# A change to a kernel

A Trainium2 kernel in raw Bass for eight cores. Each change is traced through the code before it is run; then its result is given, and at the end why.

## The inputs

From the reference program:

~~~python
kernel_name = 'mk_macaron_d1_jaxref_2048_02b817'
def setup_inputs(seed: int = 0):
    np.random.seed(seed)
    _w = jnp.asarray
    def _L0_attn_setup():
        import jax, jax.numpy as jnp
        import numpy as np
        HIDDEN = 2048
        NUM_HEADS = 16
        HEAD_DIM = 128
        WINDOW = 1024
        ROPE_THETA = 10000.0
        B, L = (1, 4096)
        def _apply_rotary(x, cos, sin):
            d2 = x.shape[-1] // 2
            x1, x2 = (x[..., :d2], x[..., d2:])
            return jnp.concatenate([x1 * cos - x2 * sin, x2 * cos + x1 * sin], axis=-1)
        key = jax.random.key(seed)
        k0, k1, k2, k3, k4 = jax.random.split(key, 5)
        s = 1.0 / np.sqrt(HIDDEN)
        return {'hidden_states': jax.random.normal(k0, (B, L, HIDDEN), dtype=jnp.float32), 'wq': jax.random.normal(k1, (HIDDEN, NUM_HEADS * HEAD_DIM), dtype=jnp.float32) * s, 'wk': jax.random.normal(k2, (HIDDEN, NUM_HEADS * HEAD_DIM), dtype=jnp.float32) * s, 'wv': jax.random.normal(k3, (HIDDEN, NUM_HEADS * HEAD_DIM), dtype=jnp.float32) * s, 'wo': jax.random.normal(k4, (NUM_HEADS * HEAD_DIM, HIDDEN), dtype=jnp.float32) * s}
    _L0_attn_in = _L0_attn_setup()
    def _L0_ffn_setup():
        import jax, jax.numpy as jnp
        import numpy as np
        TOP_K = 2
        SCALING = 32.0 / 16.0
        key = jax.random.key(seed)
        k1, k2, k3, k4 = jax.random.split(key, 4)
        B, S, D = (4, 2048, 2048)
        E, R = (8, 16)
        x = jax.random.normal(k1, (B, S, D), dtype=jnp.float32)
        gate_w = jax.random.normal(k2, (E, D), dtype=jnp.float32) * 0.02
        lora_A = jax.random.normal(k3, (E, R, D), dtype=jnp.float32) * 0.02
        lora_B = jax.random.normal(k4, (E, D, R), dtype=jnp.float32) * 0.02
        return {'x': x, 'gate_w': gate_w, 'lora_A': lora_A, 'lora_B': lora_B}
    _L0_ffn_in = _L0_ffn_setup()
    _d = {
        "L0_attn_hidden_states": _L0_attn_in["hidden_states"],
        "L0_attn_wq": _L0_attn_in["wq"],
        "L0_attn_wk": _L0_attn_in["wk"],
        "L0_attn_wv": _L0_attn_in["wv"],
        "L0_attn_wo": _L0_attn_in["wo"],
        "L0_ffn_gate_w": _L0_ffn_in["gate_w"],
        "L0_ffn_lora_A": _L0_ffn_in["lora_A"],
        "L0_ffn_lora_B": _L0_ffn_in["lora_B"],
    }
    _x0 = _d["L0_attn_hidden_states"]
    _d["L0_attn_hidden_states"] = jax.random.normal(jax.random.fold_in(jax.random.key(seed), 1), (4, 4096, 2048), dtype=_x0.dtype)
    del _x0
    return _d
~~~

## The kernel

This version passes the check below. Parts that the changes do not touch are left out, as marked.

~~~python
import numpy as np
import ml_dtypes
import concourse.bass as bass
import concourse.mybir as mybir
from concourse.bass_utils import run_bass_kernel_spmd
from concourse.bass import AP
from collections import namedtuple
from contextlib import ExitStack
F32 = mybir.dt.float32
BF16 = mybir.dt.bfloat16
U8 = mybir.dt.uint8
U32 = mybir.dt.uint32
AX = mybir.AxisListType.X
ALU = mybir.AluOpType
AF = mybir.ActivationFunctionType
BSZ, SEQ, D = 4, 4096, 2048
NH, HD, WIN = 16, 128, 1024
NCH = 16
SCALE_Q = float(128.0 ** -0.5)
NEG = -1.0e30
ER = 128
GAW = 8 + ER
G = 5
RING = 16
PTB = 6
PTW = 1152
KTB = 11
MAXT, MAXQ = 22, 18
Role = namedtuple("Role", "NT OFF NQ")
ROLES = (Role(18, 0, 18), Role(22, 8, 14))
FIRST = (0, 18)
def own_rows(core):
    r = core % 2
    return core // 2, FIRST[r] * 128, ROLES[r].NQ * 128
def bf(x):
    return np.asarray(x, dtype=ml_dtypes.bfloat16)
def _rope_columns(positions, ntiles):
    inv = 1.0 / (10000.0 ** (np.arange(0, HD, 2, dtype=np.float64) / HD))
    fr = inv[:, None] * np.asarray(positions, np.float64)[None, :]
    c, s = np.cos(fr), np.sin(fr)
    t = lambda v: v.reshape(128, ntiles, 128).transpose(1, 0, 2)
    return np.concatenate([t(np.concatenate([c, c])), t(np.concatenate([s, -s]))], axis=2)
def _host_prepare(x, wq, wk, wv, wo, gate_w, lora_A, lora_B):
# ... lines 44 to 58 left out
    for b in range(BSZ):
        for r in range(2):
            R = ROLES[r]
# ... lines 62 to 68 left out
SEMS = (
# ... lines 70 to 88 left out
class Kern:
    def __init__(self, nc, ctx):
        self.nc = nc
        dt = lambda n, s, d, k: nc.dram_tensor(n, s, d, kind=k).ap()
# ... lines 93 to 114 left out
        sb = lambda n, s, d: ctx.enter_context(nc.sbuf_tensor(n, s, d))
# ... lines 116 to 140 left out
        self.xw = [self.w1[:, 20480 + 4096 * j:24576 + 4096 * j].bitcast(F32) for j in range(3)]
        self.pT = [v(PTW * j, PTW) for j in range(PTB)]
        self.p = [v(20480, 1024), v(21504, 1024), v(6912, 1024)]
        self.xk = [self.xu[0][:, 512 * j:512 * j + 512].bitcast(BF16) for j in range(2)]
        self.xv = [self.xu[0][:, 1024 + 512 * j:1536 + 512 * j].bitcast(BF16) for j in range(2)]
        self.wqs = [self.xu[0][:], self.xu[1][:], v(12288, 4096).bitcast(F32)]
        self.q2T = [v(7936 + 512 * j, 512) for j in range(2)]
        self.o1T = [v(8960 + 512 * j, 512) for j in range(2)]
        self.ys = [v(7936 + 1024 * j, 1024).bitcast(F32) for j in range(2)]
        self.yl = self.ys + [v(20480 + 1024 * j, 1024).bitcast(F32) for j in range(2)]
        self.yl += [v(1024 * j, 1024).bitcast(F32) for j in range(4)]
        self.unTB = [v(10240, 2048), v(12288, 2048), self.xu[1][:, 1024:2048].bitcast(BF16)]
        self.oT = self.unTB[0:2]
        self.qT = [v(14336 + 1024 * j, 1024) for j in range(2)]
        self.q_sb = [v(16384 + 512 * j, 512) for j in range(2)]
        self.qt = [v(9984, 256), v(17408, 256), v(17664, 256)]
        self.x3 = v(16384, 2048)
        self.x3T = v(18432, 2048)
        self.o_sb = [v(22528 + 512 * j, 512) for j in range(3)]
        self.eps = sb("eps_sb", [128, 1], F32)
        self.stat = two("stat", [128, 24], F32)
        self.mv = two("mv", [128, 2], F32)
        self.lnv = two("lnv", [128, 1], F32)
        self.warm = sb("warm", [128, 1], F32)
        self.rstd = two("rstd", [128, 1], F32)
        self.nmr = sb("nmr", [128, 1], F32)
        self.top = sb("top", [128, 8], F32)
        self.nt0 = sb("nt0", [128, 1], F32)
        self.gden = sb("gden", [128, 1], F32)
        self.grd = sb("grd", [128, 1], F32)
        self.p8 = sb("p8", [128, 8], F32)
        self.pm8 = sb("pm8", [128, 8], F32)
        self.g_sb = sb("g_sb", [128, GAW], F32)
        self.ch = sb("ch", [128, ER], BF16)
        self.chT = sb("chT", [128, 128], BF16)
        self.nm = sb("nm", [128, 4], F32)
        self.sums = sb("sums", [128, 16], F32)
        self.rcp = sb("rcp", [128, 16], F32)
        self.ps = ctx.enter_context(nc.psum_tensor("ps_all", [128, 4096], F32))
        self.S = Sems(*[ctx.enter_context(nc.semaphore(n)) for n in SEMS])
        S = self.S
        self.ld_x = (S.ld_x0, S.ld_x1)
        self.ld_xw = (S.ld_x2, S.ld_x3, S.ld_x4)
        self.ld_wv = (S.ld_wv0, S.ld_wv1, S.ld_wv2, S.ld_wv3)
        self.ld_wk = (S.ld_wk0, S.ld_wk1, S.ld_wk2, S.ld_wk3)
        self.ld_wq = (S.ld_wq0, S.ld_wq1, S.ld_wq2)
        self.cast_q = (S.cast_qa, S.cast_qd)
        self.ld_wo = (S.ld_wo0, S.ld_wo1, S.ld_wo2, S.ld_wo3)
        self.ld_un = (S.ld_un0, S.ld_un1, S.ld_un2)
        self.ld_u = (S.ld_u0, S.ld_u1)
        self.ld_k = (S.ld_k0, S.ld_k1, S.ld_k2, S.ld_k3)
        self.ld_v = (S.ld_v0, S.ld_v1, S.ld_v2, S.ld_v3)
        self.st_k = (S.st_k0, S.st_k1, S.st_k2)
        self.st_v = (S.st_v0, S.st_v1, S.st_v2, S.st_v3)
        self.sf_k = (S.sf_k0, S.sf_k1, S.sf_k2)
        self.sf_v = (S.sf_v0, S.sf_v1, S.sf_v2, S.sf_v3, S.sf_v4, S.sf_v5, S.sf_v6, S.sf_v7)
        self.sf_un = (S.sf_un0, S.sf_un1, S.sf_un2, S.sf_un3, S.sf_un4)
        self.ld_c = (S.ld_c0, S.ld_c1)
        self.st_un = (S.st_un0, S.st_un1, S.st_un2, S.st_un3, S.st_un4)
        self.st_y = (S.st_y0, S.st_y1)
        self.st_q = (S.st_q0, S.st_q1)
        self.ld_qs = (S.ld_qs0, S.ld_qs1)
        self.ld_os = (S.ld_os0, S.ld_os1)
        self.st_o = (S.st_o0, S.st_o1)
        self.ld_kt = (S.ld_kt0, S.ld_kt1)
        self.ld_qt = (S.ld_qt0, S.ld_qt1, S.ld_qt2)
    def x(self, f):
        return self.xw[f - 2] if 2 <= f < G else self.xu[f % 2][:]
    def x_landed(self, e, f):
        if 2 <= f < G:
            e.wait_ge(self.ld_xw[f - 2], 16)
        elif f < 2:
            e.wait_ge(self.ld_x[f], 16)
        else:
            e.wait_ge(self.ld_x[f % 2], 16 * (f // 2 - 1 + f % 2))
    def bank(self, b, c0=0, c1=512):
        return self.ps[:, b * 512 + c0:b * 512 + c1]
    def keys(self, beside, m, n, h):
        if m not in beside:
            return self.ring_k(m, n, h)
        a = self.xk[beside.index(m)][:, h * 128:h * 128 + 128]
        return AP(a.tensor, a.offset, [list(a.ap[0]), [1024, n], [1, 128]])
    def values(self, beside, m, h):
        if m not in beside:
            return self.ring_v(m, h)
        return self.xv[beside.index(m)][:, h * 128:h * 128 + 128]
    def ring_k(self, m, n, h):
        a = self.w2[:, (m % RING) * 1024 + h * 128:(m % RING) * 1024 + h * 128 + 128]
        return AP(a.tensor, a.offset, [list(a.ap[0]), [1024, n], [1, 128]])
    def ring_v(self, m, h):
        o = (RING + m % RING) * 1024 + h * 128
        return self.w2[:, o:o + 128]
    def w(self, t, qd, c):
        return t[:, qd * 8192 + c * 512:qd * 8192 + c * 512 + 512]
class Count:
    def __init__(self, sem):
        self.sem, self.n = sem, 0
    def inc(self, inst):
        self.n += 1
        inst.then_inc(self.sem, 1)
    def last(self, e):
        e.wait_ge(self.sem, self.n)
VSTAGES = (
    ((), ((0, 0),), (), ()),
    ((), ((1, 0),), ((0, 1),), ()),
    (((1, 1),), ((2, 0),), ((2, 1),), ((0, 2), (1, 2))),
    (((2, 2),), ((3, 0),), ((3, 1),), ((3, 2), (0, 3))),
    (((1, 3),), ((4, 0), (2, 3), (4, 1)), ((3, 3),), ((4, 2), (4, 3))),
)
VFIRST = tuple(u for stage in VSTAGES for place in stage for u in place)
def k_order(t, qd):
    return G * qd + t if t < G else 4 * t + qd
def k_before(t, qd):
    return (t - 1, qd) if t else (G - 1, qd - 1)
def k_unit(R, t, qd):
    if t < G:
        return 4 * G + k_order(t, qd)
    if t < R.NT - 4:
        return 8 * t + qd
    return 8 * (R.NT - 4) + 4 * (t - (R.NT - 4)) + qd
def v_unit(R, t, qd):
    if t < G:
        return VFIRST.index((t, qd))
    if t < R.NT - 4:
        return 8 * t + 4 + qd
    return 8 * (R.NT - 4) + 16 + 4 * qd + (t - (R.NT - 4))
def v_order(R, t, qd):
    if t < G:
        return VFIRST.index((t, qd))
    if t < R.NT - 4:
        return 4 * t + qd
    return 4 * (R.NT - 4) + 4 * qd + (t - (R.NT - 4))
def gate_bank(f):
    return 5 if f < G else 6
def kv_bank(r):
    return r % 3 if r < 4 * G else (0, 1, 2, 5)[r % 4]
def count(n, d, k):
    return len(range(d, n, k))
def k_stored(e, K, d, n):
    own = count(4 * G, d, 3)
    e.wait_ge(K.sf_k[d], 16 * min(n, own))
    if n > own:
        e.wait_ge(K.st_k[d], 16 * (n - own))
def v_stored(e, K, d, n):
    for b in (d, d + 4):
        e.wait_ge(K.sf_v[b], 16 * count(4 * G, b, 8))
    if n > G:
        e.wait_ge(K.st_v[d], 16 * (n - G))
def c_stored(e, K, R, n):
    own = max(0, G - R.OFF)
    if own:
        e.wait_ge(K.S.sf_c, 16 * min(n, own))
    if n > own:
        e.wait_ge(K.S.st_c, 16 * (n - own))
def un_stored(e, K, R, f):
    n = len([j for j in range(R.OFF, f + 1) if j % G == f % G])
    own = 1 if f % G >= R.OFF else 0
    if n and own:
        e.wait_ge(K.sf_un[f % G], 16)
    if n > own:
        e.wait_ge(K.st_un[f % G], 16 * (n - own))
def tx(f):
    return 2 * f if f in (0, G) else 2 * f - 1
def tu(R, f):
    return 2 * f + 1 if f in (G - 1, R.NT - 1) else 2 * f + 2
def ln1(f):
    return 2 * f if f else 1
def ln2(R, f):
    return 2 * f + 3 if f < R.NT - 1 else 2 * R.NT
def masked(R, a):
    b1 = max(0, min(a, R.NQ) - max(0, 8 - R.OFF))
    b2 = max(0, a - R.NQ - max(0, 8 - R.OFF))
    return 8 * (b1 + b2)
def y_place(K, R, n):
    j, s = divmod(n, 4)
    if j < R.NQ - 2:
        return K.ys[s % 2], n // 2
    if j == R.NQ - 2:
        return K.yl[s], n // 2 if s < 2 else 0
    return K.yl[4 + s], 0
def tile_of(R, a):
    ph, i = divmod(a, R.NQ)
    e = i + R.OFF
    full = e >= 8
    kv = list(range(e - 7, e + 1)) if full else list(range(0, e + 1))
    return ph, e, kv, full
def last_use(R, m):
    ph, t = divmod(m, R.NT)
    return ph * R.NQ + min(t + 8, R.NT - 1) - R.OFF
def p_by_dve(R, n):
    return n < 8 * R.NQ and n % 2 == 1
def p_evicted(e, K, R, n):
    d = len([m for m in range(n + 1) if p_by_dve(R, m)])
    if n + 1 > d:
        e.wait_ge(K.S.p_eva, n + 1 - d)
    if d:
        e.wait_ge(K.S.p_evd, d)
def o_left(e, K, quad):
    e.wait_ge(K.S.ot_ev, quad + 1)
def pe_gate(e, K, F, bank, xnT):
    S = K.S
    for c in range(NCH):
        i = e.matmul(K.bank(bank, 0, GAW), xnT[:, c * 128:(c + 1) * 128],
                     K.gA_sb[:, c * GAW:(c + 1) * GAW], start=(c == 0), stop=(c == NCH - 1))
    i.then_inc(S.g_mm, 1)
def pe_c(e, K, F, bank):
    S = K.S
    e.wait_ge(S.g_ch, F + 1)
    e.matmul(K.bank(bank, 256, 384), K.ch[:], K.id_sb[:],
             start=True, stop=True).then_inc(S.c_mm, 1)
def pe_y(e, K, s, bank):
    e.matmul(K.bank(bank), K.chT[:], K.bs_sb[:, s * 512:(s + 1) * 512],
             start=True, stop=True).then_inc(K.S.y_mm, 1)
def pe_gate_a(e, K, f):
    S = K.S
    e.wait_ge(S.ld_ga, 16)
    e.wait_ge(S.x_ev, 4 * tx(f) + 4)
    if f < G and f >= 1:
        e.wait_ge(S.g_ch, f)
    if f >= G:
        e.wait_ge(S.y_add, 4 * f)
    pe_gate(e, K, f, gate_bank(f), K.xnT)
def pe_c_a(e, K, f):
    if 1 <= f < G:
        e.wait_ge(K.S.c_ev, f)
    pe_c(e, K, f, gate_bank(f))
def pe_t(e, K, n, half, src, ln):
    S = K.S
    e.wait_ge(S.ln_ap, ln)
    for m in range(4 * n + 2 * half, 4 * n + 2 * half + 2):
        if m >= 2:
            e.wait_ge(S.x_ev, m - 1)
        for c in range(4):
            o = (4 * (m - 4 * n) + c) * 128
            i = e.matmul(K.bank(3 + m % 2, c * 128, c * 128 + 128), src[:, o:o + 128], K.id_sb[:],
                         start=True, stop=True)
        i.then_inc(S.x_mm, 1)
def pe_tx(e, K, f, half):
    pe_t(e, K, tx(f), half, K.xn[0], ln1(f))
def pe_tu(e, K, R, f, half):
    if f >= G:
        last = k_unit(R, f - G, 3) if f < 2 * G else v_unit(R, f - G, 3)
        e.wait_ge(K.S.kv_mm, last + 1)
    pe_t(e, K, tu(R, f), half, K.xn[1], ln2(R, f))
def pe_ya(e, K, f, s):
    S = K.S
    if s == 0:
        e.wait_ge(S.ld_bs, 16)
        e.wait_ge(S.c_ev, f + 1)
        if f >= 1:
            e.wait_ge(S.y_add, 4 * f)
    if s >= 2:
        e.wait_ge(S.y_add, 4 * f + s - 1)
    pe_y(e, K, s, 7 - s % 2)
def pe_unit_free(e, K, R, r, t):
    S = K.S
    e.wait_ge(S.x_ev, 4 * tu(R, t) + 4)
    if 3 <= r < 4 * G + 2:
        e.wait_ge(S.kv_ev, r - 2 if r < 4 * G else r - 1)
    elif r >= 4 * G + 2:
        e.wait_ge(S.kv_ev, r - 3)
def pe_k(e, K, R, t, qd):
    r = k_unit(R, t, qd)
    if t == 0:
        e.wait_ge(K.ld_wk[qd], 64)
    pe_unit_free(e, K, R, r, t)
    for n in range(4 * NCH):
        hh, c = divmod(n, NCH)
        i = e.matmul(K.bank(kv_bank(r), hh * 128, hh * 128 + 128),
                     K.w(K.w1, qd, c)[:, hh * 128:hh * 128 + 128],
                     K.unT[t % G][:, c * 128:(c + 1) * 128], start=(c == 0), stop=(c == NCH - 1))
    i.then_inc(K.S.kv_mm, 1)
def pe_v(e, K, R, t, qd, c0=0, c1=NCH):
    if t == 0 and c0 == 0:
        e.wait_ge(K.ld_wv[qd], 64)
    r = v_unit(R, t, qd)
    if c0 == 0:
        pe_unit_free(e, K, R, r, t)
    for c in range(c0, c1):
        i = e.matmul(K.bank(kv_bank(r)), K.unT[t % G][:, c * 128:(c + 1) * 128], K.w(K.w2, qd, c),
                     start=(c == 0), stop=(c == NCH - 1))
    if c1 == NCH:
        i.then_inc(K.S.kv_mm, 1)
def pe_phase_a(e, K, R):
    S = K.S
    e.wait_ge(S.ld_id, 16)
    for half in range(2):
        pe_tx(e, K, 0, half)
    pe_gate_a(e, K, 0)
    pe_c_a(e, K, 0)
    pe_ya(e, K, 0, 0)
    pe_ya(e, K, 0, 1)
    for half in range(2):
        pe_tx(e, K, 1, half)
    pe_ya(e, K, 0, 2)
    pe_ya(e, K, 0, 3)
    pe_gate_a(e, K, 1)
    for d in range(G):
        f, (u, v, w, z) = d + 1, VSTAGES[d]
        if f < G:
            pe_c_a(e, K, f)
        pe_tu(e, K, R, d, 0)
        for t, qd in u:
            pe_v(e, K, R, t, qd)
        pe_tu(e, K, R, d, 1)
        if f < G:
            pe_ya(e, K, f, 0)
            pe_ya(e, K, f, 1)
        for t, qd in v:
            pe_v(e, K, R, t, qd)
        if f < G:
            pe_ya(e, K, f, 2)
        if f + 1 < G:
            pe_tx(e, K, f + 1, 0)
        if f < G:
            pe_ya(e, K, f, 3)
        if f + 1 < G:
            pe_tx(e, K, f + 1, 1)
        for t, qd in w:
            pe_v(e, K, R, t, qd, 0, 6)
        if f + 1 < G:
            pe_gate_a(e, K, f + 1)
        for t, qd in w:
            pe_v(e, K, R, t, qd, 6, NCH)
        for t, qd in z:
            pe_v(e, K, R, t, qd)
    for half in range(2):
        pe_tx(e, K, G, half)
    for qd in range(4):
        f = G + qd // 2
        for t in range(G):
            if qd % 2 == 0 and t == 0:
                pe_gate_a(e, K, f)
            if qd % 2 == 0 and t == 1:
                pe_c_a(e, K, f)
            if qd % 2 == 0 and t >= 2:
                pe_ya(e, K, f, t - 2)
            pe_k(e, K, R, t, qd)
            if qd % 2 == 0 and t == 4:
                pe_ya(e, K, f, 3)
            if qd == 1 and t in (0, 1):
                pe_tx(e, K, G + 1, t)
            if qd == 3 and t in (1, 2):
                pe_tu(e, K, R, G, t - 1)
            if qd == 3 and t in (3, 4):
                pe_tx(e, K, G + 2, t - 3)
    for t in range(G, R.NT):
        f = t + 2
        if f < R.NT:
            pe_gate_a(e, K, f)
        pe_k(e, K, R, t, 0)
        if f < R.NT:
            pe_c_a(e, K, f)
        if t + 1 < R.NT:
            pe_tu(e, K, R, t + 1, 0)
        for qd in range(1, 4):
            pe_k(e, K, R, t, qd)
            if qd == 1 and t + 1 < R.NT:
                pe_tu(e, K, R, t + 1, 1)
            if qd >= 2 and f + 1 < R.NT:
                pe_tx(e, K, f + 1, qd - 2)
            if f < R.NT:
                pe_ya(e, K, f, qd - 1)
        if t < R.NT - 4:
            pe_v(e, K, R, t, 0)
        if f < R.NT:
            pe_ya(e, K, f, 3)
        if t < R.NT - 4:
            for qd in range(1, 4):
                pe_v(e, K, R, t, qd)
    for qd in range(4):
        for t in range(R.NT - 4, R.NT):
            pe_v(e, K, R, t, qd)
def q_order(R, i, k):
    if k < 2:
        return 4 * i - 2 + k if i else k
    return 4 * i + k + 2 if i < R.NQ - 1 else 4 * i + k
def q_left(R, j):
    return q_order(R, max(i for i in range(R.NQ) if i % 3 == j), 3) + 1
def pe_q(e, K, R, i, k, c0, c1):
    S = K.S
# ... lines 522 to 536 left out
def region_free(e, K, R, n):
    e.wait_ge(K.S.a_exp, min(n, 16 * R.NQ))
def region(K, n):
    return K.ps[:, (n % 2) * 1024:(n % 2) * 1024 + 1024]
def beside_p(K, R, j, n):
    c0 = 512 if j < R.NQ - 1 else 0
    return region(K, n + 1)[:, c0:1024]
def pe_scores(e, K, R, a, h):
    S = K.S
# ... lines 546 to 596 left out
def pe_av(e, K, R, a, pr):
    S = K.S
# ... lines 599 to 608 left out
    for h in (2 * pr, 2 * pr + 1):
# ... lines 610 to 613 left out
        for b in range(len(kv)):
            if full and b == len(kv) - 1:
                e.wait_ge(S.pm, 2 * (masked(R, a) + h + 1))
            x = e.matmul(out, pT[:, b * 128:(b + 1) * 128], K.values(beside, base + kv[b], h),
                         start=(b == 0), stop=(not full and b == len(kv) - 1))
        if full:
            x = e.matmul(out, pT[:, 1024:1152], K.ring_v(base + et - 8, h),
                         start=False, stop=True)
    x.then_inc(S.av_mm, 1)
def pe_p(e, K, R, n):
    S = K.S
    if not 0 <= n < 16 * R.NQ:
        return
    e.wait_ge(S.a_exp, n + 1)
    out, p = region(K, n)[:, 0:512].bitcast(BF16), K.p[n % 3]
    for b in range(len(tile_of(R, n // 8)[2])):
        m = e.transpose(out[:, b * 128:(b + 1) * 128], p[:, b * 128:(b + 1) * 128], K.id_sb[:])
    m.then_inc(S.p_mm, 1)
def pe_ot(e, K, R, quad, n):
    S = K.S
    if quad < 0:
        return
    e.wait_ge(S.av_ev, quad + 1)
    region_free(e, K, R, n)
    out, o = region(K, n + 1)[:, 512:1024].bitcast(BF16), K.o_sb[quad % 3]
    for b in range(4):
        m = e.transpose(out[:, b * 128:(b + 1) * 128], o[:, b * 128:(b + 1) * 128], K.id_sb[:])
    m.then_inc(S.ot_mm, 1)
def pe_phase_b1(e, K, R):
    S = K.S
# ... lines 644 to 648 left out
    for a in range(R.NQ):
        q = a + 1 < R.NQ
        for h in range(8):
# ... lines 652 to 658 left out
            if q:
                pe_q(e, K, R, a + 1 - h // 4, h // 2, c1, c2)
            if not q and h < 2:
                pe_q(e, K, R, a, h + 2, 0, 64)
            if h in (1, 3) and a >= 1:
# ... lines 664 to 666 left out
def pe_o(e, K, R, i, qd, c0, c1):
    S = K.S
# ... lines 669 to 688 left out
def pe_x3(e, K, R, j, x, n):
    S = K.S
# ... lines 691 to 704 left out
def pe_gate_b(e, K, R, j, n):
    S = K.S
    region_free(e, K, R, n)
    e.wait_ge(S.x3_ev, 2 * j + 2)
    out = beside_p(K, R, j, n)[:, 0:GAW]
    for c in range(NCH):
        i = e.matmul(out, K.x3T[:, c * 128:(c + 1) * 128],
                     K.gA_sb[:, c * GAW:(c + 1) * GAW], start=(c == 0), stop=(c == NCH - 1))
    i.then_inc(S.g_mm, 1)
def pe_gate_last(e, K, R, n):
    S = K.S
    j = R.NQ - 1
    out = region(K, n + 1)[:, 0:GAW]
    for k, c in enumerate((8, 9, 10, 11, 12, 13, 14, 15, 0, 1, 2, 3, 4, 5, 6, 7)):
        if k in (0, 8):
            e.wait_ge(S.x3_ev, 2 * j + 1 + k // 8)
        if k in (4, 12):
            e.wait_ge(S.x3_evd, 1 + k // 8)
        i = e.matmul(out, K.x3T[:, c * 128:(c + 1) * 128],
                     K.gA_sb[:, c * GAW:(c + 1) * GAW], start=(k == 0), stop=(k == NCH - 1))
    i.then_inc(S.g_mm, 1)
def pe_c_b(e, K, R, j, n):
    S = K.S
    region_free(e, K, R, n)
    e.wait_ge(S.g_ch, R.NT + j + 1)
    e.matmul(beside_p(K, R, j, n)[:, 0:128], K.ch[:], K.id_sb[:],
             start=True, stop=True).then_inc(S.c_mm, 1)
def pe_y_b(e, K, R, j, s):
    S = K.S
    n = 4 * j + s
    if s == 0:
        e.wait_ge(S.c_ev, R.NT + j + 1)
    e.wait_ge(S.o_add, min(n + 8, 4 * R.NQ))
    if n >= 2:
        e.wait_ge(S.y_add, 4 * R.NT + n - 1)
    pe_y(e, K, s, 6 - s % 2)
O_STEPS = ((0, 6, 13), (13, 14, 16), (0, 4, 9), (9, 12, 16), (0, 4, 9), (9, 12, 16))
def pe_phase_b2(e, K, R):
    S = K.S
# ... lines 744 to 791 left out
def dve_bn(e, K, L, xu, q):
    e.bn_stats(K.stat[L % 2][:, 6 * q:6 * q + 6],
               xu[:, q * 512:(q + 1) * 512]).then_inc(K.S.ln_st, 1)
def dve_aggr(e, K, L):
    S = K.S
    e.wait_ge(S.ln_st, 4 * L + 4)
    e.bn_aggr(K.mv[L % 2][:], K.stat[L % 2][:]).then_inc(S.ln_var, 1)
def dve_apply(e, K, L, xu, out):
    e.wait_ge(K.S.ln_rstd, L + 1)
    e.tensor_scalar(out, xu, K.mv[L % 2][:, 0:1], K.rstd[L % 2][:, 0:1],
                    ALU.subtract, ALU.mult).then_inc(K.S.ln_ap, 1)
def dve_stats1(e, K, f):
    K.x_landed(e, f)
    for q in range(4):
        dve_bn(e, K, ln1(f) - 1, K.x(f), q)
    dve_aggr(e, K, ln1(f) - 1)
def dve_apply1(e, K, f):
    S = K.S
    if f >= 1:
        e.wait_ge(S.x_mm, 4 * tx(f - 1) + 4)
    dve_apply(e, K, ln1(f) - 1, K.x(f), K.xn[0])
def dve_ln1(e, K, f):
    dve_stats1(e, K, f)
    dve_apply1(e, K, f)
def dve_apply2(e, K, R, f):
    S = K.S
    if f >= 1:
        e.wait_ge(S.x_mm, 4 * tu(R, f - 1) + 4)
    dve_apply(e, K, ln2(R, f) - 1, K.x(f), K.xn[1])
def dve_ln2(e, K, R, f):
    dve_aggr(e, K, ln2(R, f) - 1)
    dve_apply2(e, K, R, f)
def dve_top(e, K, own, lg):
    own.inc(e.max(K.top[:], lg))
    own.last(e)
    e.tensor_single_scalar(K.nt0[:], K.top[:, 0:1], -1.0, ALU.mult).then_inc(K.S.g_top, 1)
def dve_gates(e, K, own, F, lg, hh):
    S = K.S
    e.wait_ge(S.g_ex, F + 1)
    own.inc(e.scalar_tensor_tensor(K.pm8[:], lg, K.top[:, 1:2], K.p8[:], ALU.is_ge, ALU.mult,
                                   accum_out=K.gden[:, 0:1]))
    own.last(e)
    own.inc(e.reciprocal(K.grd[:], K.gden[:]))
    own.last(e)
    if F >= 1:
        e.wait_ge(S.c_mm, F)
    c8 = K.pm8[:]
    cbc = AP(c8.tensor, c8.offset, [list(c8.ap[0]), [1, 8], [0, 16]])
    e.scalar_tensor_tensor(K.ch[:].rearrange("p (x r) -> p x r", x=8),
                           hh.rearrange("p (x r) -> p x r", x=8), K.grd[:, 0:1], cbc,
                           ALU.mult, ALU.mult).then_inc(S.g_ch, 1)
def dve_top_a(e, K, own, f):
    e.wait_ge(K.S.g_mm, f + 1)
    dve_top(e, K, own, K.bank(gate_bank(f), 0, 8))
def dve_ch_a(e, K, own, f):
    dve_gates(e, K, own, f, K.bank(gate_bank(f), 0, 8), K.bank(gate_bank(f), 8, GAW))
def dve_gates_a(e, K, own, f):
    dve_top_a(e, K, own, f)
    dve_ch_a(e, K, own, f)
def dve_y(e, K, R, f, s):
    S = K.S
    e.wait_ge(S.y_mm, 4 * f + s + 1)
    x = K.x(f)[:, s * 512:(s + 1) * 512]
    e.tensor_add(x, x, K.bank(7 - s % 2)).then_inc(S.y_add, 1)
    e.wait_ge(S.y_add, 4 * f + s + 1)
    dve_bn(e, K, ln2(R, f) - 1, K.x(f), s)
def dve_y_out(e, K, R, j, s):
    S = K.S
    F, n = R.NT + j, 4 * j + s
    e.wait_ge(S.y_mm, 4 * F + s + 1)
    out, before = y_place(K, R, n)
    if before:
        e.wait_ge(K.st_y[n % 2], 16 * before)
    e.tensor_add(out, K.xu[j % 2][:, s * 512:(s + 1) * 512],
                 K.bank(6 - s % 2)).then_inc(S.y_add, 1)
def dve_rope(e, K, r, src, table, out):
    S = K.S
    ta, tb = K.rt_a[r % 2], K.rt_b[r % 2]
    h4 = lambda v: v.rearrange("p (h t) -> p h t", h=4)
    def heads(lo, hi, c0):
        a = table[lo:hi, c0:c0 + 128]
        return AP(a.tensor, a.offset, [list(a.ap[0]), [0, 4], [1, 128]])
    e.tensor_tensor(h4(ta), h4(src), heads(0, 128, 0), ALU.mult).then_inc(S.rope_t, 1)
    e.tensor_tensor(h4(tb[0:64, :]), h4(src[64:128, :]), heads(64, 128, 128),
                    ALU.mult).then_inc(S.rope_t, 1)
    e.tensor_tensor(h4(tb[64:128, :]), h4(src[0:64, :]), heads(0, 64, 128),
                    ALU.mult).then_inc(S.rope_t, 1)
    e.wait_ge(S.rope_t, 3 * r + 3)
    e.tensor_tensor(out, ta, tb, ALU.add).then_inc(S.rope, 1)
def dve_rope_k(e, K, R, t, qd):
    r = k_order(t, qd)
    if t < G:
        e.wait_ge(K.S.ld_tab, 16 * G)
    else:
        e.wait_ge(K.ld_kt[t % 2], 16 * ((t - G) // 2 + 1))
    if r >= 3:
        k_stored(e, K, r % 3, r // 3)
    e.wait_ge(K.S.kv_ev, k_unit(R, t, qd) + 1)
    dve_rope(e, K, r, K.k_sb[r % 4], K.kt[t % KTB], K.kT[r % 3])
WQBUF = (0, 1, 2, 0, 1, 2, 0, 1, 2, 0, 1, 0, 1, 0, 1, 0)
def wq_before(j):
    same = [i for i in range(j) if WQBUF[i] == WQBUF[j]]
    return same[-1] if same else None
def cast_wq(e, K, R, j):
    qd, g = divmod(j, 4)
    b = WQBUF[j]
    e.wait_ge(K.S.kv_mm, k_unit(R, R.NT - 1, 3) + 1)
    e.wait_ge(K.ld_wq[b], 16 * len([i for i in range(j + 1) if WQBUF[i] == b]))
    return K.w1[:, qd * 8192 + g * 2048:qd * 8192 + g * 2048 + 2048], K.wqs[b]
def dve_phase_a(e, K, R, own):
    dve_ln1(e, K, 0)
    dve_stats1(e, K, 1)
    dve_gates_a(e, K, own, 0)
    dve_apply1(e, K, 1)
    for f in range(G):
        dve_y(e, K, R, f, 0)
        if f >= 1:
            dve_apply1(e, K, f + 1)
        for s in range(1, 4):
            dve_y(e, K, R, f, s)
        dve_aggr(e, K, ln2(R, f) - 1)
        if f + 1 < G:
            dve_top_a(e, K, own, f + 1)
        dve_apply2(e, K, R, f)
        if f + 1 < G:
            dve_ch_a(e, K, own, f + 1)
            dve_stats1(e, K, f + 2)
    for qd in range(4):
        f = G + qd // 2
        for t in range(G):
            if qd % 2 == 0 and t == 0:
                dve_gates_a(e, K, own, f)
                dve_ln1(e, K, f + 1)
            if qd % 2 == 0 and t >= 2:
                dve_y(e, K, R, f, t - 2)
            dve_rope_k(e, K, R, t, qd)
            if qd % 2 == 0 and t == 4:
                dve_y(e, K, R, f, 3)
                dve_aggr(e, K, ln2(R, f) - 1)
                if f == G:
                    dve_apply2(e, K, R, f)
            if qd == 3 and t == 1:
                dve_apply2(e, K, R, f)
    for t in range(G, R.NT):
        f = t + 2
        if f < R.NT:
            dve_gates_a(e, K, own, f)
            if f + 1 < R.NT:
                dve_ln1(e, K, f + 1)
        dve_rope_k(e, K, R, t, 0)
        for qd in range(1, 4):
            dve_rope_k(e, K, R, t, qd)
            if f < R.NT:
                dve_y(e, K, R, f, qd - 1)
        if f < R.NT:
            dve_y(e, K, R, f, 3)
            dve_ln2(e, K, R, f)
    for j in range(1, NCH, 2):
        out, src = cast_wq(e, K, R, j)
        e.tensor_copy(out, src).then_inc(K.S.cast_qd, 1)
def dve_rope_q(e, K, R, i, k):
    S = K.S
    g = q_order(R, i, k)
    r = 4 * R.NT + g
    if k == 0:
        e.wait_ge(K.ld_qt[i % 3], 16 * (i // 3 + 1))
        if i >= 2:
            e.wait_ge(S.s_mm, 8 * (i - 1))
    if k >= 2 and i >= 1:
        e.wait_ge(K.st_q[k - 2], 16 * i)
    e.wait_ge(S.q_ev, g + 1)
    dve_rope(e, K, r, K.q_sb[g % 2], K.qt[i % 3],
             K.q2T[k - 2] if k >= 2 else K.qT[i % 2][:, k * 512:(k + 1) * 512])
def dve_max(e, K, R, a, h):
    S = K.S
    ph, et, kv, full = tile_of(R, a)
    n = 8 * a + h
    e.wait_ge(S.s_mm, n + 1)
    reg = K.ps[:, (n % 2) * 1024:(n % 2) * 1024 + 1024]
    if full:
        m = masked(R, a) + h
        e.copy_predicated(reg[:, 896:1024], K.sel_sb[:],
                          K.bank(4, (n % 4) * 128, (n % 4) * 128 + 128)).then_inc(S.a_sel, 1)
        e.wait_ge(S.a_sel, m + 1)
    e.reduce_max(K.nm[:, n % 4:n % 4 + 1], reg[:, 0:128 * len(kv)], axis=AX,
                 negate=True).then_inc(S.a_max, 1)
def dve_rcp(e, K, quad):
    S = K.S
    c = 4 * (quad % 4)
    e.wait_ge(S.a_exp, 4 * quad + 4)
    e.reciprocal(K.rcp[:, c:c + 4], K.sums[:, c:c + 4]).then_inc(S.a_rcp, 1)
def dve_p(e, K, R, n):
    S = K.S
    if n < 0 or not p_by_dve(R, n):
        return
    w = 128 * len(tile_of(R, n // 8)[2])
    pT = p_place(e, K, R, n)
    e.wait_ge(S.p_mm, n + 1)
    e.tensor_copy(pT[:, 0:w], region(K, n)[:, 0:512].bitcast(BF16)[:, 0:w]).then_inc(S.p_evd, 1)
def dve_phase_b1(e, K, R):
    for k in range(2):
        dve_rope_q(e, K, R, 0, k)
    for a in range(R.NQ):
        q = a + 1 < R.NQ
        for h in range(8):
            dve_max(e, K, R, a, h)
            dve_p(e, K, R, 8 * a + h - 1)
            if h == 0 and a >= 1:
                dve_rope_q(e, K, R, a - 1, 3)
            if h in (2, 4, 6) and q:
                dve_rope_q(e, K, R, a + 1 - h // 6, h // 2 - 1)
            if h in (1, 3) and not q:
                dve_rope_q(e, K, R, a, h // 2 + 2)
            if h == 3 and a >= 1:
                dve_rcp(e, K, 2 * a - 1)
            if h == 7:
                dve_rcp(e, K, 2 * a)
def dve_o(e, K, R, i, qd):
    S = K.S
    g = 4 * i + qd
    if i < 2 and qd == 0:
        for sem in K.cast_q:
            e.wait_ge(sem, 8)
    if i >= 2:
        e.wait_ge(S.y_add, 4 * R.NT + g - 7)
    e.wait_ge(S.o_mm, g + 1)
    e.wait_ge(K.ld_u[g % 2], 16 * (g // 2 + 1))
    xu = K.xu[i % 2]
    e.tensor_add(xu[:, qd * 512:(qd + 1) * 512], K.uq[g % 2],
                 K.bank(5 + g % 2)).then_inc(S.o_add, 1)
    e.wait_ge(S.o_add, g + 1)
    dve_bn(e, K, 2 * R.NT + i, xu, qd)
def dve_ln3(e, K, R, j):
    S = K.S
    L = 2 * R.NT + j
    e.wait_ge(S.ln_st, 4 * L + 4)
    e.bn_aggr(K.mv[L % 2][:], K.stat[L % 2][:]).then_inc(S.ln_ag, 1)
    e.wait_ge(S.ln_ag, j + 1)
    e.tensor_single_scalar(K.mv[L % 2][:, 0:1], K.mv[L % 2][:, 0:1], -1.0,
                           ALU.mult).then_inc(S.ln_var, 1)
def dve_ln3_last(e, K, R):
    S = K.S
    j = R.NQ - 1
    L = 2 * R.NT + j
    e.wait_ge(S.ln_nm, j + 1)
    e.wait_ge(S.x3_mm, 2 * j)
    e.tensor_scalar(K.x3[:, 1024:2048], K.xu[j % 2][:, 1024:2048], K.rstd[L % 2][:, 0:1],
                    K.nmr[:, 0:1], ALU.mult, ALU.add).then_inc(S.x3_apd, 1)
def dve_x3_last(e, K, R, x, n):
    S = K.S
    j = R.NQ - 1
    e.wait_ge(S.x3_mm, 2 * j + 2 - x)
    e.wait_ge(S.g_mm, R.NT + j)
    e.tensor_copy(K.x3T[:, x * 1024 + 512:x * 1024 + 1024],
                  region(K, n + 1)[:, 512:1024]).then_inc(S.x3_evd, 1)
def dve_phase_b2(e, K, R, own):
    S = K.S
    for i in range(R.NQ + 4):
        a = R.NQ + i
        att = i < R.NQ
        o2 = 0 <= i - 2 < R.NQ
        y4, f3 = 0 <= i - 4 < R.NQ, 0 <= i - 3 < R.NQ
        for h in range(8):
            if att:
                dve_max(e, K, R, a, h)
            dve_p(e, K, R, 8 * a + h - 1)
            if h == 3 and i <= R.NQ:
                dve_rcp(e, K, 2 * a - 1)
            if h in (1, 3, 5) and y4 and i != R.NQ + 2:
                dve_y_out(e, K, R, i - 4, h // 2 + 1)
            if h == 7 and f3:
                dve_y_out(e, K, R, i - 3, 0)
            if h == 7 and att:
                dve_rcp(e, K, 2 * a)
            if h < 2 and i == R.NQ + 2:
                dve_x3_last(e, K, R, 1 - h, 8 * a + h)
            if h == 1 and i == R.NQ + 2:
                dve_y_out(e, K, R, R.NQ - 2, 2)
                dve_y_out(e, K, R, R.NQ - 2, 3)
            if h == 3 and i == R.NQ + 2:
                e.wait_ge(S.g_mm, R.NT + R.NQ)
                dve_top(e, K, own, region(K, 8 * a + 3)[:, 0:8])
            elif h == 3 and f3:
                e.wait_ge(S.g_cp, i - 2)
                dve_top(e, K, own, K.g_sb[:, 0:8])
            if h in (0, 1, 3, 5) and o2:
                dve_o(e, K, R, i - 2, (h + 1) // 2)
            if h == 4 and i == R.NQ + 2:
                lg = region(K, 8 * a + 3)
                dve_gates(e, K, own, R.NT + R.NQ - 1, lg[:, 0:8], lg[:, 8:GAW])
            elif h == 4 and f3:
                dve_gates(e, K, own, R.NT + i - 3, K.g_sb[:, 0:8], K.g_sb[:, 8:GAW])
            if h == 5 and o2:
                dve_ln3(e, K, R, i - 2)
            if h == 7 and i == R.NQ + 1:
                dve_y_out(e, K, R, R.NQ - 2, 1)
                dve_ln3_last(e, K, R)
def act_rstd(e, K, L):
    S = K.S
    e.wait_ge(S.ln_var, L + 1)
    e.activation(K.lnv[L % 2][:], K.mv[L % 2][:, 1:2], AF.Ln,
                 bias=K.eps[:, 0:1]).then_inc(S.ln_as, 1)
    e.wait_ge(S.ln_as, L + 1)
    e.activation(K.rstd[L % 2][:], K.lnv[L % 2][:, 0:1], AF.Exp,
                 scale=-0.5).then_inc(S.ln_rstd, 1)
def act_gex(e, K, F, lg):
    S = K.S
    e.wait_ge(S.g_top, F + 1)
    if F >= 1:
        e.wait_ge(S.g_ch, F)
    e.activation(K.p8[:], lg, AF.Exp, bias=K.nt0[:, 0:1]).then_inc(S.g_ex, 1)
def act_c(e, K, R, F, src):
    S = K.S
    e.wait_ge(S.c_mm, F + 1)
    if F >= 1:
        e.wait_ge(S.y_mm, 4 * F)
    if min(F, R.NT) > R.OFF:
        c_stored(e, K, R, min(F, R.NT) - R.OFF)
    e.activation(K.chT[:], src, AF.Copy).then_inc(S.c_ev, 1)
def act_k(e, K, R, t, qd):
    S = K.S
    r, o = k_unit(R, t, qd), k_order(t, qd)
    if o >= 4:
        e.wait_ge(S.rope, o - 3)
    else:
        e.wait_ge(K.sf_v[4 + o], 16 * count(4 * G, 4 + o, 8))
    e.wait_ge(S.kv_mm, r + 1)
    e.activation(K.k_sb[o % 4], K.bank(kv_bank(r)), AF.Copy).then_inc(S.kv_ev, 1)
def v_place(K, t, o):
    if t < G:
        return (K.v_sb + K.k_sb)[o % 8]
    return K.v_sb[o % 4]
def act_v(e, K, R, t, qd):
    S = K.S
    r, o = v_unit(R, t, qd), v_order(R, t, qd)
    if t >= G:
        v_stored(e, K, o % 4, o // 4)
    elif o >= 8:
        e.wait_ge(K.sf_v[o % 8], 16 * (o // 8))
    e.wait_ge(S.kv_mm, r + 1)
    e.activation(v_place(K, t, o), K.bank(kv_bank(r)), AF.Copy).then_inc(S.kv_ev, 1)
def act_t(e, K, n, half, out):
    S = K.S
    for q in (2 * half, 2 * half + 1):
        e.wait_ge(S.x_mm, 4 * n + q + 1)
        e.activation(out[:, q * 512:(q + 1) * 512], K.bank(3 + q % 2), AF.Copy).then_inc(S.x_ev, 1)
def act_tx(e, K, f, *halves):
    if f >= 1:
        e.wait_ge(K.S.g_mm, f)
    for half in halves or range(2):
        act_t(e, K, tx(f), half, K.xnT)
def act_tu(e, K, R, f, half):
    if f >= G and f - G >= R.OFF:
        un_stored(e, K, R, f - G)
    act_t(e, K, tu(R, f), half, K.unT[f % G])
def act_gex_a(e, K, f):
    act_gex(e, K, f, K.bank(gate_bank(f), 0, 8))
def act_c_a(e, K, R, f):
    act_c(e, K, R, f, K.bank(gate_bank(f), 256, 384))
def act_first(e, K):
    e.wait_ge(K.S.eps, 1)
    e.activation(K.warm[:], K.eps[:], AF.Ln)
def act_phase_a(e, K, R):
    S = K.S
    act_rstd(e, K, 0)
    act_tx(e, K, 0)
    act_rstd(e, K, 1)
    act_gex_a(e, K, 0)
    act_c_a(e, K, R, 0)
    act_tx(e, K, 1)
    act_rstd(e, K, ln2(R, 0) - 1)
    act_gex_a(e, K, 1)
    for d in range(G):
        f, (u, v, w, z) = d + 1, VSTAGES[d]
        if f < G:
            act_c_a(e, K, R, f)
        act_t(e, K, tu(R, d), 0, K.unT[d])
        for t, qd in u:
            act_v(e, K, R, t, qd)
        act_t(e, K, tu(R, d), 1, K.unT[d])
        if f < G:
            act_rstd(e, K, ln1(f + 1) - 1)
        for t, qd in v:
            act_v(e, K, R, t, qd)
        if f + 1 < G:
            act_tx(e, K, f + 1)
        if f < G:
            act_rstd(e, K, ln2(R, f) - 1)
        if f + 1 < G:
            act_gex_a(e, K, f + 1)
        for t, qd in w + z:
            act_v(e, K, R, t, qd)
    act_tx(e, K, G)
    for qd in range(4):
        f = G + qd // 2
        for t in range(G):
            if qd % 2 == 0 and t == 0:
                act_gex_a(e, K, f)
            if qd % 2 == 0 and t == 1:
                act_c_a(e, K, R, f)
                act_rstd(e, K, ln1(f + 1) - 1)
            act_k(e, K, R, t, qd)
            if qd % 2 == 0 and t == 4:
                act_rstd(e, K, ln2(R, f) - 1)
            if qd == 1 and t in (0, 1):
                act_tx(e, K, G + 1, t)
            if qd == 3 and t in (1, 2):
                act_tu(e, K, R, G, t - 1)
            if qd == 3 and t in (3, 4):
                act_tx(e, K, G + 2, t - 3)
    for t in range(G, R.NT):
        f = t + 2
        if f < R.NT:
            act_gex_a(e, K, f)
        act_k(e, K, R, t, 0)
        if f < R.NT:
            act_c_a(e, K, R, f)
            if f + 1 < R.NT:
                act_rstd(e, K, ln1(f + 1) - 1)
        if t + 1 < R.NT:
            act_tu(e, K, R, t + 1, 0)
        for qd in range(1, 4):
            act_k(e, K, R, t, qd)
            if qd == 1 and t + 1 < R.NT:
                act_tu(e, K, R, t + 1, 1)
            if qd >= 2 and f + 1 < R.NT:
                act_tx(e, K, f + 1, qd - 2)
        if t < R.NT - 4:
            act_v(e, K, R, t, 0)
        if f < R.NT:
            act_rstd(e, K, ln2(R, f) - 1)
        if t < R.NT - 4:
            for qd in range(1, 4):
                act_v(e, K, R, t, qd)
    for qd in range(4):
        for j in range(4):
            act_v(e, K, R, R.NT - 4 + j, qd)
            if j % 2 == 1:
                out, src = cast_wq(e, K, R, 4 * qd + j - 1)
                e.activation(out, src, AF.Copy).then_inc(S.cast_qa, 1)
def act_q(e, K, R, i, k):
    S = K.S
    g = q_order(R, i, k)
    if g >= 2:
        e.wait_ge(S.rope, 4 * R.NT + g - 1)
    else:
        e.wait_ge(S.rope, 4 * R.NT)
    e.wait_ge(S.q_mm, g + 1)
    e.activation(K.q_sb[g % 2], K.bank(5 + g % 2), AF.Copy, scale=SCALE_Q).then_inc(S.q_ev, 1)
def act_exp(e, K, R, a, h):
    S = K.S
    ph, et, kv, full = tile_of(R, a)
    n, w = 8 * a + h, 128 * len(kv)
    e.wait_ge(S.a_max, n + 1)
    if n >= 3:
        e.wait_ge(S.p_mm, n - 2)
    e.activation(K.p[n % 3][:, 0:w], K.ps[:, (n % 2) * 1024:(n % 2) * 1024 + w], AF.Exp,
                 bias=K.nm[:, n % 4:n % 4 + 1],
                 accum_out=K.sums[:, n % 16:n % 16 + 1]).then_inc(S.a_exp, 1)
def p_place(e, K, R, n):
    if n >= PTB:
        e.wait_ge(K.S.av_mm, (n - PTB) // 2 + 1)
    return K.pT[n % PTB]
def act_p(e, K, R, n):
    S = K.S
    if not 0 <= n < 16 * R.NQ or p_by_dve(R, n):
        return
    w = 128 * len(tile_of(R, n // 8)[2])
    pT = p_place(e, K, R, n)
    e.wait_ge(S.p_mm, n + 1)
    e.activation(pT[:, 0:w], region(K, n)[:, 0:512].bitcast(BF16)[:, 0:w],
                 AF.Copy).then_inc(S.p_eva, 1)
def act_ot(e, K, R, quad, n):
    S = K.S
# ... lines 1266 to 1282 left out
def act_av(e, K, R, quad):
    S = K.S
# ... lines 1285 to 1295 left out
def act_phase_b1(e, K, R):
# ... lines 1297 to 1300 left out
    for a in range(R.NQ):
        q = a + 1 < R.NQ
        for h in range(8):
# ... lines 1304 to 1307 left out
            if h % 2 == 1 and q:
                act_q(e, K, R, a + 1 - h // 4, h // 2)
            if h < 2 and not q:
                act_q(e, K, R, a, h + 2)
            if h == 3 and a >= 1:
# ... lines 1313 to 1315 left out
def act_nm3(e, K, R, j):
    S = K.S
    L = 2 * R.NT + j
    act_rstd(e, K, L)
    e.wait_ge(S.ln_rstd, L + 1)
    if j >= 1:
        e.wait_ge(S.x3_ap, 2 * j)
    e.activation(K.nmr[:], K.mv[L % 2][:, 0:1], AF.Copy,
                 scale=K.rstd[L % 2][:, 0:1]).then_inc(S.ln_nm, 1)
def act_ln3(e, K, R, j, x):
    S = K.S
    L = 2 * R.NT + j
    e.wait_ge(S.ln_nm, j + 1)
    if j >= 1:
        e.wait_ge(S.x3_mm, 2 * j)
    c0 = 1024 * x
    e.activation(K.x3[:, c0:c0 + 1024], K.xu[j % 2][:, c0:c0 + 1024], AF.Identity,
                 bias=K.nmr[:, 0:1], scale=K.rstd[L % 2][:, 0:1]).then_inc(S.x3_ap, 1)
def act_x3(e, K, R, j, x, n):
    S = K.S
    e.wait_ge(S.x3_mm, 2 * j + x + 1)
    if j >= 1:
        e.wait_ge(S.g_mm, R.NT + j)
    e.activation(K.x3T[:, x * 1024:(x + 1) * 1024],
                 region(K, n + 1)[:, 512:1024].bitcast(BF16), AF.Copy).then_inc(S.x3_ev, 1)
def act_x3_last(e, K, R, x, n):
    S = K.S
    j = R.NQ - 1
    e.wait_ge(S.x3_mm, 2 * j + 2 - x)
    e.wait_ge(S.g_mm, R.NT + j)
    e.activation(K.x3T[:, x * 1024:x * 1024 + 512], region(K, n + 1)[:, 0:512],
                 AF.Copy).then_inc(S.x3_ev, 1)
def act_phase_b2(e, K, R):
    S = K.S
# ... lines 1350 to 1384 left out
def cast_piece(e, K, j):
    qd, g = divmod(j, 4)
    e.dma_start(out=K.wob[qd][:, g * 4:(g + 1) * 4, :],
                in_=K.wod[g * 512:(g + 1) * 512, qd * 512:(qd + 1) * 512].rearrange(
                    "(c p) w -> p c w", p=128)).then_inc(K.S.cast_o, 16)
def load_w(e, dst, src, qd, g, sem):
    o = qd * 8192 + g * 2048
    e.dma_start(out=dst[:, o:o + 2048].rearrange("p (c w) -> p c w", c=4),
                in_=src[g * 512:(g + 1) * 512, qd * 512:(qd + 1) * 512].rearrange(
                    "(c p) w -> p c w", p=128)).then_inc(sem, 16)
def load_wo(e, K, R, n):
    j, x = divmod(n, 4)
    if n == 0:
        e.wait_ge(K.S.cast_o, 256)
    if x == 0:
        e.wait_ge(K.S.q_mm, q_order(R, R.NQ - 1, j) + 1)
    o = j * 8192 + x * 2048
    e.dma_start(out=K.w1[:, o:o + 2048].rearrange("p (c w) -> p c w", c=4),
                in_=K.wob[j][:, x * 4:(x + 1) * 4, :]).then_inc(K.ld_wo[j], 16)
def st_k(e, K, t, qd, sem):
    o = k_order(t, qd)
    e.wait_ge(K.S.rope, o + 1)
    e.dma_start(out=K.kTd[t][:, qd * 512:(qd + 1) * 512], in_=K.kT[o % 3]).then_inc(sem[o % 3], 16)
def st_v(e, K, R, t, qd, sem):
    o = v_order(R, t, qd)
    e.wait_ge(K.S.kv_ev, v_unit(R, t, qd) + 1)
    e.dma_start(out=K.vs[t][:, qd * 512:(qd + 1) * 512], in_=v_place(K, t, o)).then_inc(sem[o % len(sem)], 16)
def st_c(e, K, R, f, sem):
    if f >= R.OFF:
        e.wait_ge(K.S.c_ev, f + 1)
        e.dma_start(out=K.cTd[f - R.OFF], in_=K.chT[:]).then_inc(sem, 16)
def st_un(e, K, R, f, sem):
    if f >= R.OFF:
        e.wait_ge(K.S.x_ev, 4 * tu(R, f) + 4)
        e.dma_start(out=K.unTs[f - R.OFF], in_=K.unT[f % G]).then_inc(sem[f % G], 16)
def pool_first(e, K):
    S = K.S
# ... lines 1422 to 1432 left out
def pool_phase_a(e, K, R):
    S = K.S
# ... lines 1435 to 1477 left out
def pool_k_load(e, K, R, m):
    S = K.S
# ... lines 1480 to 1492 left out
def pool_v_load(e, K, R, m):
    S = K.S
# ... lines 1495 to 1510 left out
def pool_mask(e, K, R, n):
    S = K.S
    a, h = divmod(n, 8)
    ph, et, kv, full = tile_of(R, a)
    p_evicted(e, K, R, n)
    if full:
        pT = K.pT[n % PTB]
        e.tensor_tensor(pT[:, 1024:1152], pT[:, 896:1024], K.mwt_sb[:], ALU.mult).then_inc(S.pm, 1)
        e.tensor_tensor(pT[:, 896:1024], pT[:, 896:1024], K.mct_sb[:], ALU.mult).then_inc(S.pm, 1)
def pool_st_q(e, K, R, i, qd):
    e.wait_ge(K.S.rope, 4 * R.NT + q_order(R, i, qd) + 1)
    e.dma_start(out=K.qTd[i][:, (qd - 2) * 512:(qd - 1) * 512],
                in_=K.q2T[qd - 2]).then_inc(K.st_q[qd - 2], 16)
def pool_st_o(e, K, quad):
    o_left(e, K, quad)
    i, j = divmod(quad, 2)
    e.dma_start(out=K.oTd[i][:, j * 512:(j + 1) * 512], in_=K.o1T[j]).then_inc(K.st_o[j], 16)
def pool_qT(e, K, R, i):
    S = K.S
    a = R.NQ + i
    e.wait_ge(S.s_mm, 8 * (a - 1))
    e.wait_ge(S.st_q0, 16 * (i + 1))
    e.wait_ge(S.st_q1, 16 * (i + 1))
    e.dma_start(out=K.qT[a % 2], in_=K.qTd[i]).then_inc(K.ld_qs[i % 2], 16)
def release(R, m):
    return last_use(R, m - RING) if m >= RING else -1
def ring_loads(R):
    m, plan, most = R.OFF + 2, [], 2 if R.OFF else 1
    for a in range(2 * R.NQ):
        b = a + 2
        need = R.OFF + b if b < R.NQ else R.NT + R.OFF + b - R.NQ
        now = []
        while m < 2 * R.NT and release(R, m) < a and (len(now) < most or m <= need):
            now.append(m)
            m += 1
        plan.append(now)
    return plan
def late(R):
    return [m for m in range(R.NT, R.NT + R.OFF + 1) if release(R, m) == R.NQ - 1]
def pool_tmp(e, K, R):
    S = K.S
    for sem in K.cast_q:
        e.wait_ge(sem, 8)
    for j, m in enumerate(late(R)):
        t = m - R.NT
        e.dma_start(out=K.xk[j], in_=K.kTd[t][:, 1024:2048]).then_inc(S.ld_tmp, 16)
        e.dma_start(out=K.xv[j], in_=K.vs[t][:, 1024:2048]).then_inc(S.ld_tmp, 16)
def pool_phase_b1(e, K, R):
    S = K.S
# ... lines 1560 to 1588 left out
def pool_st_y(e, K, R, i, s):
    n = 4 * i + s
    e.wait_ge(K.S.y_add, 4 * (R.NT + i) + s + 1)
    e.dma_start(out=K.yd[i][:, s * 512:(s + 1) * 512], in_=y_place(K, R, n)[0]).then_inc(K.st_y[n % 2], 16)
def pool_oT(e, K, R, i):
    S = K.S
    if i >= 2:
        e.wait_ge(S.o_mm, 4 * (i - 1))
    else:
        e.wait_ge(S.q_mm, q_left(R, i))
    e.wait_ge(S.st_o0, 16 * (i + 1))
    e.wait_ge(S.st_o1, 16 * (i + 1))
    e.dma_start(out=K.oT[i % 2][:, 0:1024], in_=K.oTd[i]).then_inc(K.ld_os[i % 2], 16)
def pool_phase_b2(e, K, R):
    S = K.S
# ... lines 1604 to 1632 left out
def sp_kt(e, K, R, t):
    S = K.S
    if KTB <= t < R.NT:
        e.wait_ge(S.rope, k_order(t - KTB, 3) + 1)
    if t < G:
        e.dma_start(out=K.kt[t], in_=K.qtd[t]).then_inc(S.ld_tab, 16)
    elif t < R.NT:
        if t >= G + 2:
            e.wait_ge(K.ld_kt[t % 2], 16 * ((t - G) // 2))
        e.dma_start(out=K.kt[t % KTB], in_=K.qtd[t]).then_inc(K.ld_kt[t % 2], 16)
def sp_x(e, K, R, f):
    if f < 2:
        e.wait_ge(K.S.ln_ap, ln2(R, f))
        e.dma_start(out=K.xu[f][:], in_=K.xd[6 - f]).then_inc(K.ld_x[f], 16)
    elif f + 2 < R.NT:
        e.wait_ge(K.S.ln_ap, ln2(R, f))
        e.dma_start(out=K.x(f), in_=K.xd[f + 2]).then_inc(K.ld_x[f % 2], 16)
def sp_xw(e, K, f):
    e.dma_start(out=K.x(f), in_=K.xd[f]).then_inc(K.ld_xw[f - 2], 16)
def sp_first(e, K):
    S = K.S
    e.dma_start(out=K.xu[0][:], in_=K.xd[0]).then_inc(S.ld_x0, 16)
    e.dma_start(out=K.id_sb[:], in_=K.idd[:]).then_inc(S.ld_id, 16)
    e.dma_start(out=K.xu[1][:], in_=K.xd[1]).then_inc(S.ld_x1, 16)
def sp_phase_a(e, K, R):
    S = K.S
# ... lines 1659 to 1701 left out
def sp_wq(e, K, R, j):
    S = K.S
    i, b = wq_before(j), WQBUF[j]
    if i is not None:
        e.wait_ge(K.cast_q[i % 2], i // 2 + 1)
    elif b < 2:
# ... lines 1708 to 1715 left out
def sp_un_load(e, K, R, i):
    S = K.S
# ... lines 1718 to 1728 left out
def sp_qt(e, K, R, i):
    S = K.S
    if i == 0:
        for f in range(R.NT - G, R.NT):
            un_stored(e, K, R, f)
    elif i >= 3:
        e.wait_ge(S.rope, 4 * R.NT + q_order(R, i - 3, 3) + 1)
    else:
        e.wait_ge(S.rope, 4 * R.NT)
    e.dma_start(out=K.qt[i % 3], in_=K.qtd[R.OFF + i]).then_inc(K.ld_qt[i % 3], 16)
def sp_phase_b1(e, K, R):
    S = K.S
# ... lines 1741 to 1754 left out
def sp_u(e, K, R, i, s):
    S = K.S
    g = 4 * i + s
    if g == 0:
        e.wait_ge(S.rope, 4 * R.NT + 4 * R.NQ)
    if g >= 2:
        e.wait_ge(S.o_add, g - 1)
    e.dma_start(out=K.uq[g % 2],
                in_=K.xd[R.OFF + i][:, s * 512:(s + 1) * 512]).then_inc(K.ld_u[g % 2], 16)
def sp_cu(e, K, R, i):
    S = K.S
    if i < 2:
        e.wait_ge(S.rope, 4 * R.NT + 4 * R.NQ)
        c_stored(e, K, R, R.NQ)
    else:
        e.wait_ge(S.o_mm, 4 * (i - 1))
    e.dma_start(out=K.cu[i % 2], in_=K.cTd[i]).then_inc(K.ld_c[i % 2], 16)
def sp_phase_b2(e, K, R):
    S = K.S
# ... lines 1774 to 1789 left out
def each_role(e, K, program):
    v = e.value_load(K.roled[0:1, 0:1])
    with e.If(v == 0):
        program(ROLES[0])
    with e.Else():
        program(ROLES[1])
def build():
    nc = bass.Bass("TRN2", target_bir_lowering=False)
    with ExitStack() as ctx:
        K = Kern(nc, ctx)
        blk = ctx.enter_context(nc.Block())
        @blk.tensor
        def _(e):
            def program(R):
                pe_phase_a(e, K, R)
                pe_phase_b1(e, K, R)
                pe_phase_b2(e, K, R)
            each_role(e, K, program)
        @blk.vector
        def _(e):
            def program(R):
                own = Count(K.S.g_dv)
                dve_phase_a(e, K, R, own)
                dve_phase_b1(e, K, R)
                dve_phase_b2(e, K, R, own)
            each_role(e, K, program)
        @blk.scalar
        def _(e):
            def program(R):
                act_phase_a(e, K, R)
                act_phase_b1(e, K, R)
                act_phase_b2(e, K, R)
            act_first(e, K)
            each_role(e, K, program)
        @blk.gpsimd
        def _(e):
            def program(R):
                pool_phase_a(e, K, R)
                pool_phase_b1(e, K, R)
                pool_phase_b2(e, K, R)
            pool_first(e, K)
            each_role(e, K, program)
        @blk.sync
        def _(e):
            def program(R):
                sp_phase_a(e, K, R)
                sp_phase_b1(e, K, R)
                sp_phase_b2(e, K, R)
            sp_first(e, K)
            each_role(e, K, program)
# ... lines 1840 to 1854 left out
~~~

## The check

Each version is built for the chip and then run in the instruction-level simulator with its race detector on. The run must end, and the outputs must be finite and agree with the reference within bounds. A version can fail by a data race, a semaphore race, a deadlock, NaN or inf, wrong values, a read of memory that it has not written, or a refusal by the build. The simulator fills memory that was never written with NaN and refuses most reads of bytes that still belong to an earlier tile.

## Change 1, to the kernel above

~~~diff
--- before.py
+++ after.py
@@ -328,7 +328,7 @@
     ph, t = divmod(m, R.NT)
     return ph * R.NQ + min(t + 8, R.NT - 1) - R.OFF
 def p_by_dve(R, n):
-    return n < 8 * R.NQ and n % 2 == 1
+    return n % 2 == 1
 def p_evicted(e, K, R, n):
     d = len([m for m in range(n + 1) if p_by_dve(R, m)])
     if n + 1 > d:
~~~

### Trace

1. The diff has one hunk. `p_by_dve` loses `n < 8 * R.NQ` and keeps `n % 2 == 1`. It decides who copies the transposed P from PSUM region `n % 2` to `K.pT[n % PTB]`, and is read by `p_evicted` (`p_eva`, `p_evd`), `dve_p` and `act_p`. No shape, buffer or semaphore is added.

2. What does it alter in B1? There n runs from 0 to 8·NQ−1 and the removed clause was true throughout. For n=1 both versions give True and for n=2 both give False. B1 is unchanged, including `p_evicted` for n below 8·NQ.

3. In B2 odd n from 8·NQ move from Scalar to Vector. Does Vector reach them? `dve_phase_b2` holds `dve_p(e, K, R, 8 * a + h - 1)` unconditionally, with `a = R.NQ + i`. For role 0 (NQ=18) at i=0: h=0 gives n=143, h=1 gives 144 (even, returns), h=2 gives 145, which is now copied. Scalar returns for 145 in `act_p` through `p_by_dve(R, n)`. One engine takes each n, so nothing is copied twice.

4. Do the counts agree? For n=145, `p_evicted` has d = 73 (odd values 1..145), and waits for `p_eva` ≥ 146−73 = 73 and `p_evd` ≥ 73. Vector increments `p_evd` once per odd n, Scalar `p_eva` once per even n. They agree. Calls of `p_evicted` in `pe_scores` or `pe_av` are partly left out; the printed one in `pool_mask` is consistent.

5. Is the new access legal and ordered? Vector reads region 1, columns 0:512 viewed as BF16, a single PSUM input, and writes SBUF BF16; the Trainium skill's PSUM page allows a VectorE read of any dtype at a multiple of its element size. `e.wait_ge(S.p_mm, n + 1)` puts it behind the transposes, and `p_place` waits for `av_mm` ≥ (145−6)//2+1 = 70, which covers the pair holding head 139, the former user of slot 145 % 6 = 1. This middle trip closes.

6. The last trips: the loop is `for i in range(R.NQ + 4)`, so a runs to 2·NQ+3, past the last attention tile. `act_p` and `pe_p` test `0 <= n < 16 * R.NQ`. `dve_p` tests only `n < 0 or not p_by_dve(R, n)`. Was the upper limit of `dve_p` supplied solely by the removed clause? Its body has no other bound, and its call in B2 is not under `if att`. So yes.

7. Role 0 at i=18, a=36, 8a=288. h=0: n=287, a real head; waits for `p_mm` ≥ 288, which `pe_p` for n=287 supplies. h=1: n=288, even, returns. h=2: n=289, odd, so it proceeds. `tile_of(R, 36)`: divmod(36,18) = (2,0), e=0, kv=[0], w=128; no error in building. `p_place` waits for `av_mm` ≥ (289−6)//2+1 = 142, within the 144 pairs. Then `e.wait_ge(S.p_mm, 290)`.

8. Can `p_mm` reach 290? The printed increment is `m.then_inc(S.p_mm, 1)` in `pe_p`, once per n, and `pe_p` returns unless n < 288. The total is 288. The left-out parts of the Tensor programme can call `pe_p` with larger n, but that guard still returns. Role 1 (NQ=14): i=14, a=28, h=2 gives n=225 and a wait for 226 against a total of 224. Both roles stop the same way.

9. What follows on Vector? After n=289 in program order come, at h=3 of the same i, `dve_rcp`, the gating top, and `dve_o(e, K, R, 16, 2)`, then all later `dve_y_out`. None issues, so `y_add` stays short and `pool_st_y` waits for the last rows. Every engine depending on `o_add` or `y_add` halts too.

10. Could something fail earlier? A PSUM conflict on banks 2 and 3 in B2 would need an access by another engine that no wait orders against Vector's; the lines of `pe_scores` and `pe_ot`'s callers are partly left out. A cycle inside B2 would be the same class.

11. Weighing: the transfer of odd heads to Vector is consistent up to n = 16·NQ−1. The waits for `p_mm` ≥ 290 and ≥ 226 can be met on no schedule. The forecast is a hang in the tail of B2 on both roles.

Verdict before the run: it deadlocks (chance of passing: 2 in 100).

### Result

The version deadlocked.

~~~text
DeadlockException: Deadlock detected!
simulate(): machine quiescent with 5 timeline(s) still parked — deadlock:
  Core 0: DVE waits for PE, PE waits for DVE.
  The program has branches, so an instruction said to be still to come may never run.
  Core 0: DVE is stuck at I-47971 (EventSemaphore, just before kernel.py:990): p_mm (Sem195) is 288 and must be >= 290. PE I-31490 (Matmult, kernel.py:630) would add 1, but comes 9505 instructions after I-21985, where PE is stuck; 223 more instructions would add to it.
  Core 0: PE is stuck at I-21985 (EventSemaphore, just before kernel.py:682): y_add (Sem220) is 130 and must be >= 131. DVE I-47977 (TensorTensor, kernel.py:865) would add 1, but comes 6 instructions after I-47971, where DVE is stuck; 157 more instructions would add to it.
  Core 0: SP is stuck at I-64125 (EventSemaphore, just before kernel.py:1762): o_add (Sem228) is 66 and must be >= 67. DVE I-47985 (TensorTensor, kernel.py:1020) would add 1, but comes 14 instructions after I-47971, where DVE is stuck; 61 more instructions would add to it.
  Core 0: PL is stuck at I-61720 (EventSemaphore, just before kernel.py:1592): y_add (Sem220) is 130 and must be >= 131. DVE I-47977 (TensorTensor, kernel.py:865) would add 1, but comes 6 instructions after I-47971, where DVE is stuck; 157 more instructions would add to it.
  Core 0: ACT is stuck at I-56229 (EventSemaphore, just before kernel.py:1293): a_rcp (Sem234) is 71 and must be >= 72. DVE I-47974 (Reciprocal, kernel.py:982) would add 1, but comes 3 instructions after I-47971, where DVE is stuck; 56 more instructions would add to it.
~~~

## Trying a fix

Steps 6 to 8 name it: Vector on core 0 stops at line 990 with `p_mm` 288 against 290, n=289. A repair must end `dve_p` at `16 * R.NQ`, as `act_p` and `pe_p` do, keeping real odd heads on Vector.

~~~diff
--- before.py
+++ after.py
@@ -983,5 +983,5 @@
 def dve_p(e, K, R, n):
     S = K.S
-    if n < 0 or not p_by_dve(R, n):
+    if not 0 <= n < 16 * R.NQ or not p_by_dve(R, n):
         return
     w = 128 * len(tile_of(R, n // 8)[2])
~~~

Vector now copies n=287 or n=223 last and returns for larger n, so no wait exceeds the 288 or 224 transposes. All real copies on core 0 had already passed in the failed run. Remaining risks are a tail hazard that the stop hid, such as the last tile's reuse of columns 0:512, or a left-out wait naming `p_eva` directly. Vector's later work on that tile follows its last copy, which makes the first unlikely. Chance of passing: 90 in 100.

The patched version passed the check.

The run confirms that ending `dve_p` at `16 * R.NQ` cures the hang and that no second fault reported by the check was hidden behind it; the patched version was not run on a chip. The call that waited on a count beyond the transposes now returns. The patch adds no order and gives up no part of the change: the odd heads of both phases stay on Vector. The printed lines show no other copy of P without this limit.

## Why change 1 failed

The rule comes from the code: a wait must not ask a semaphore for more than its increments can bring. Before the change, `n < 8 * R.NQ` in `p_by_dve` protected `dve_p`: in phase B2 it returned for every n from 8·NQ on, the calls past the last tile included. A chip would hang as well: the Trainium skill, Debugging Trainium Hangs, names unsatisfiable semaphore waits as a cause of hangs.

The trace in hindsight. The forecast of a deadlock was right, and steps 6 to 8 decided it.

Step 9 is false in its order: "the gating top, and `dve_o(e, K, R, 16, 2)`, then all later `dve_y_out`". At h=3 `dve_y_out(e, K, R, 14, 2)` stands between `dve_rcp` and the top; it is I-47977, whose missing `y_add` holds PE and Pool.

Step 10 is too wide with "banks 2 and 3": the odd-n copy reads columns 1024 to 1535, bank 2 alone.

Step 10 rested on left-out lines of `pe_scores` and of `pe_ot`'s callers, and step 4 partly on left-out calls of `p_evicted`. The first run reported no earlier failure, and the pass of the patched version settles both for the check. Role 1's shortfall follows from the code; the message names core 0 only.

To carry over. When a predicate that chooses an engine is widened, check whether its old bound also limited a call that the loop makes past the last real index, and compare each wait reached there with the total that its guarded producer can give.
